# Staging slots for the first block's value-weight pieces in a fused attention and gated-FFN kernel

A Trainium2 kernel in Tile, reviewed for correctness before it was run.

## The reference

~~~python
import numpy as np
import jax
import jax.numpy as jnp
def _softmax(x, axis=-1):
    return jax.nn.softmax(x, axis=axis)
def _gelu(x):
    return jax.nn.gelu(x, approximate=True)
def _silu(x):
    return jax.nn.silu(x)
def _sigmoid(x):
    return jax.nn.sigmoid(x)
def _layernorm(x, axis=-1, eps=1e-05):
    m = jnp.mean(x, axis=axis, keepdims=True)
    v = jnp.var(x, axis=axis, keepdims=True)
    return (x - m) / jnp.sqrt(v + eps)
def _scatter_add(tgt, idx, src, axis=0):
    return tgt.at[idx].add(src)
def _segment_sum(src, seg, n):
    return jax.ops.segment_sum(src, seg, n)
kernel_name = 'mk_prb_d1_jaxref_r2_013e1a'
def setup_inputs(seed: int=0):
    np.random.seed(seed)
    _w = jnp.asarray
    def _L0_attn_setup():
        import jax, jax.numpy as jnp
        import numpy as np
        H = 2048
        D = H // 4
        key = jax.random.key(seed)
        k1, k2, k3, k4, k5 = jax.random.split(key, 5)
        x = jax.random.normal(k1, (4, 2048, H), dtype=jnp.float32)
        s_in = 1.0 / np.sqrt(H)
        Wqkv = jax.random.normal(k2, (H, 3 * D), dtype=jnp.float32) * s_in
        bqkv = jax.random.normal(k3, (3 * D,), dtype=jnp.float32) * 0.01
        Wo = jax.random.normal(k4, (D, H), dtype=jnp.float32) * (1.0 / np.sqrt(D))
        bo = jax.random.normal(k5, (H,), dtype=jnp.float32) * 0.01
        return {'x': x, 'Wqkv': Wqkv, 'bqkv': bqkv, 'Wo': Wo, 'bo': bo}
    _L0_attn_in = _L0_attn_setup()
    def _L0_ffn_setup():
        import jax, jax.numpy as jnp
        import numpy as np
        IN_F = 2048
        OUT_F = 2048
        RANK = 8
        NUM_EXPERTS = 64
        TOP_K = 16
        ROUTER_DIM = 16
        ALPHA = 32
        SCALING = ALPHA / TOP_K
        BOTTLENECK = NUM_EXPERTS * RANK
        key = jax.random.key(seed)
        ks = jax.random.split(key, 5)
        x = jax.random.normal(ks[0], (4, 2048, IN_F), dtype=jnp.float32)
        bound_a = float(np.sqrt(6.0 / IN_F))
        A_w = jax.random.uniform(ks[1], (BOTTLENECK, IN_F), jnp.float32, -bound_a, bound_a)
        B_w = jax.random.normal(ks[2], (OUT_F, BOTTLENECK), dtype=jnp.float32) * 0.02
        Wq_w = jax.random.normal(ks[3], (ROUTER_DIM, IN_F), dtype=jnp.float32) * 0.02
        keys = jax.random.normal(ks[4], (NUM_EXPERTS, ROUTER_DIM), dtype=jnp.float32) * 0.01
        return {'x': x, 'A_w': A_w, 'B_w': B_w, 'Wq_w': Wq_w, 'keys': keys}
    _L0_ffn_in = _L0_ffn_setup()
    _d = {'L0_attn_x': _L0_attn_in['x'], 'L0_attn_Wqkv': _L0_attn_in['Wqkv'], 'L0_attn_bqkv': _L0_attn_in['bqkv'], 'L0_attn_Wo': _L0_attn_in['Wo'], 'L0_attn_bo': _L0_attn_in['bo'], 'L0_ffn_A_w': _L0_ffn_in['A_w'], 'L0_ffn_B_w': _L0_ffn_in['B_w'], 'L0_ffn_Wq_w': _L0_ffn_in['Wq_w'], 'L0_ffn_keys': _L0_ffn_in['keys']}
    _x0 = _d['L0_attn_x']
    _d['L0_attn_x'] = jax.random.normal(jax.random.fold_in(jax.random.key(seed), 1), (2, 2048, 2048), dtype=_x0.dtype)
    del _x0
    return _d
def reference(L0_attn_x, L0_attn_Wqkv, L0_attn_bqkv, L0_attn_Wo, L0_attn_bo, L0_ffn_A_w, L0_ffn_B_w, L0_ffn_Wq_w, L0_ffn_keys):
    def _L0_attn_ref(x, Wqkv, bqkv, Wo, bo):
        import jax, jax.numpy as jnp
        import numpy as np
        H = 2048
        D = H // 4
        B, S, C = x.shape
        d = C // 4
        qkv = jnp.einsum('bsc,cf->bsf', x, Wqkv) + bqkv
        qkv = qkv.reshape(B, S, 3, d)
        q, k, v = (qkv[:, :, 0], qkv[:, :, 1], qkv[:, :, 2])
        scale = 1.0 / jnp.sqrt(jnp.float32(d)).astype(x.dtype)
        attn = jnp.einsum('bqd,bkd->bqk', q, k) * scale
        attn = jax.nn.softmax(attn, axis=-1)
        out = jnp.einsum('bqk,bkd->bqd', attn, v)
        return jnp.einsum('bqd,dc->bqc', out, Wo) + bo
    def _L0_ffn_ref(x, A_w, B_w, Wq_w, keys):
        import jax, jax.numpy as jnp
        import numpy as np
        IN_F = 2048
        OUT_F = 2048
        RANK = 8
        NUM_EXPERTS = 64
        TOP_K = 16
        ROUTER_DIM = 16
        ALPHA = 32
        SCALING = ALPHA / TOP_K
        BOTTLENECK = NUM_EXPERTS * RANK
        q = jnp.einsum('bsd,rd->bsr', x, Wq_w)
        scores = jnp.einsum('bsr,er->bse', q, keys)
        top_vals, top_idx = jax.lax.top_k(scores, TOP_K)
        top_w = jax.nn.softmax(top_vals, axis=-1)
        gate = jnp.sum(jax.nn.one_hot(top_idx, NUM_EXPERTS, dtype=top_w.dtype) * top_w[..., None], axis=-2)
        z = jnp.einsum('bsd,nd->bsn', x, A_w)
        z = z.reshape(*z.shape[:-1], NUM_EXPERTS, RANK)
        z_gated = (z * gate[..., None]).reshape(*z.shape[:-2], BOTTLENECK)
        out = jnp.einsum('bsn,on->bso', z_gated, B_w) * SCALING
        return out
    x = L0_attn_x
    xn = _layernorm(x, axis=-1)
    x = x + _L0_attn_ref(xn, L0_attn_Wqkv, L0_attn_bqkv, L0_attn_Wo, L0_attn_bo) + _L0_ffn_ref(xn, L0_ffn_A_w, L0_ffn_B_w, L0_ffn_Wq_w, L0_ffn_keys)
    return x
_drawn_inputs = setup_inputs
def setup_inputs(seed=0):
    import zlib
    import numpy as np
    out = dict(_drawn_inputs(seed))
    spreads = {}
    factors = {'L0_attn_bqkv': 5.802, 'L0_attn_bo': 5.737}
    for name, (base, spread) in spreads.items():
        noise = np.random.default_rng([zlib.crc32(name.encode()), seed]).standard_normal(out[name].shape)
        drawn = base * np.exp(spread * noise) if base else spread * noise
        out[name] = jnp.asarray(drawn.astype(out[name].dtype))
    for name, factor in factors.items():
        out[name] = (out[name] * factor).astype(out[name].dtype)
    return out
~~~

## The kernel before

This version deadlocked:

~~~text
DeadlockException: Deadlock detected!
Tile qr_4261 (needed by I-4262, InstMemset from kernel.py::242) is waiting for a slot of tag 'qr' (without tag= or offset=, a tile's tag is its name) of pool 'const' (bufs=1); all of that tag's slots are held by qr_873.
Tile ws_446 (needed by I-447, InstDMACopy from kernel.py::214) is waiting for a slot of tag 'B26' of pool 'sb' (bufs=1); all of that tag's slots are held by xh_302.
Tile wh_901 (needed by I-902, InstTensorCopy from kernel.py::93) is waiting for a slot of tag 'G0' of pool 'sb' (bufs=1); all of that tag's slots are held by wh_367.
Tile ws_1040 (needed by I-1041, InstDMACopy from kernel.py::214) is waiting for a slot of tag 'h0' of pool 'sb' (bufs=1); all of that tag's slots are held by ws_899.
Tile ws_1074 (needed by I-1075, InstDMACopy from kernel.py::214) is waiting for a slot of tag 'h1' of pool 'sb' (bufs=1); all of that tag's slots are held by ws_938.
Tile ws_1108 (needed by I-1109, InstDMACopy from kernel.py::214) is waiting for a slot of tag 'h2' of pool 'sb' (bufs=1); all of that tag's slots are held by ws_972.
Tile ws_1140 (needed by I-1141, InstDMACopy from kernel.py::214) is waiting for a slot of tag 'h3' of pool 'sb' (bufs=1); all of that tag's slots are held by ws_1006.
Tile wh_940 (needed by I-941, InstTensorCopy from kernel.py::93) is waiting for a slot of tag 'G1' of pool 'sb' (bufs=1); all of that tag's slots are held by wh_371.
[cut]
~~~

Parts that the change does not touch are left out, as marked.

~~~python
from contextlib import ExitStack
import concourse.bass as bass
import concourse.tile as tile
from concourse import mybir
from concourse.masks import make_identity
from concourse._compat import with_exitstack
F32 = mybir.dt.float32
FR = mybir.dt.float32r
AF = mybir.ActivationFunctionType
ALU = mybir.AluOpType
AX = mybir.AxisListType
PSUM = bass.MemoryType.PSUM
DRAM = bass.MemoryType.DRAM
P = 128
C = 2048
NCH = C // P
D = 512
ND = D // P
NE = 64
RANK = 8
RD = 16
TOPK = 16
T = 512
NT = T // P
VH = (D + RD) // 2
EPS = 1e-5
SCALE = 1.0 / (512.0 ** 0.5)
LOW = -3.0e38
def raw(ap):
    return ap.bitcast(F32)
class Ring:
    def __init__(self, pool, *tags):
        self.pool, self.tags, self.n = pool, tags, 0
    def __call__(self, shape, dtype, name):
# ... lines 35 to 39 left out
        whole = self.pool.tile([shape[0], n], dtype, name=name, tag=t, bufs=1)
# ... lines 41 to 46 left out
PASSES = ((1, 0), (0, 1), (0, 0))
@with_exitstack
def attn_ffn_kernel(ctx: ExitStack, tc, x, xT, wq, wv, wob, bqk, bv, bo, keysT, out):
    nc = tc.nc
    NTOK = x.shape[0]
    SEQ = 2048
    NB = NTOK // T
    BPB = SEQ // T
    NK = SEQ // P
    HC = NCH // 2
    NFP = 6
    dram = ctx.enter_context(tc.tile_pool(name="scratch", bufs=1, space=DRAM))
    const = ctx.enter_context(tc.tile_pool(name="const", bufs=1))
    sb = ctx.enter_context(tc.tile_pool(name="sb", bufs=1))
    psum = ctx.enter_context(tc.tile_pool(name="psum", bufs=1, space=PSUM))
    def big(*js):
        return Ring(sb, *(f"B{j}" for j in js))
    def wide(*js):
        return Ring(sb, *(f"G{j}" for j in js))
    def half(*js):
        return Ring(sb, *(f"H{j}" for j in js))
    def mid(*js):
        return Ring(sb, *(f"h{j}" for j in js))
    order = [(f"B{j}", 1024) for j in range(37)] + [(f"G{j}", 17 * 64) for j in range(10)]
    order += [(f"h{j}", 9 * 64) for j in range(4)] + [(f"H{j}", 512) for j in range(9)]
    for tag, words in order:
        sb.tile([P, words], F32, name=f"slot{tag}", tag=tag, bufs=1)
    banks = list(range(7))
    def acc(n=None):
# ... lines 76 to 78 left out
        return psum.tile([P, T], F32, name="acc", tag=f"acc{n}", bufs=1)
    def misc(shape=None):
        return psum.tile(shape or [P, T], F32, name="misc", tag="misc", bufs=1)
    ident = const.tile([P, P], F32, name="ident")
    make_identity(nc, ident)
    nhalf = const.tile([P, NT], F32, name="nhalf")
# ... lines 85 to 90 left out
        return ctx_
    def split_hi(hi, src):
        return nc.scalar.copy(hi, src)
    def split_lo(lo, src, hi, eng=None):
        return (eng or nc.vector).tensor_tensor(lo, src, raw(hi), ALU.subtract)
    def product(ps, st, mv, first, end, more=False):
        for n, (a_, b_) in enumerate(PASSES):
            last["pe"] = nc.tensor.matmul(
                ps, st(a_), mv(b_), start=first and n == 0, stop=end and n == 2,
                skip_group_check=more,
            )
    def scratch(name, n):
        return [dram.tile([P, 2, T], F32, name=f"{name}{j}") for j in range(n)]
    q_d, k_d = ([scratch(f"{c}_d{i}_", 2) for i in range(NB)] for c in "qk")
    qs_d = [scratch(f"qs_d{j}_", 4) for j in range(NB // 2)]
    kp_d = [
        [dram.tile([P, 2, n, 2, 2, P], F32, name=f"kp_d{kb}_{s}") for s, n in enumerate((2, 2, 2, 1))]
        for kb in range(NB)
    ]
    v_d = [scratch(f"v_d{i}_", NT) for i in range(NB)]
    oz_d = [dram.tile([2, ND, P, T], F32, name=f"oz_d{i}") for i in range(NB)]
    sq_d = [[dram.tile([P, HC * P], F32, name=f"sq_d{k}_{fp}") for fp in range(NFP)] for k in range(4)]
    sv_d = [[dram.tile([P, HC // 2, VH], F32, name=f"sv_d{k}_{g}") for g in range(2)] for k in range(4)]
    tw_d = [[dram.tile([P, 2, 2, T], F32, name=f"tw_d{p}_{kk}") for kk in range(ND)] for p in range(2)]
    def oz_at(i, kind, c):
        return oz_d[i][c // 2, 2 * kind + c % 2]
    pending = []
    def store(dst, src):
        pending.append((dst, src))
    def flush():
        for dst, src in pending:
            last["store"] = nc.sync.dma_start(dst, src)
        pending.clear()
    GROUPS = ((10, 11, 12, 13), (16, 17, 18, 19), (20, 21, 0, 1), (2, 3, 4, 5))
    T_SLOTS = (14, 15, 30, 31, 22, 23, 24, 36, 34, 35, 32, 33)
    XH0 = [s for n in range(3) for s in (GROUPS[3][n + 1], T_SLOTS[8 + n])] + [26, T_SLOTS[11]]
    XH1 = [s for n in range(3) for s in (GROUPS[2][n + 1], T_SLOTS[n])] + [None, T_SLOTS[3]]
    def split_room(at):
        if at is None:
            return [half(k)([P, T], FR, "xh") for k in (7, 8)]
        t = big(at)([P, 2, T], FR, "xh")
        return [t[:, k, :] for k in range(2)]
    r_t = big(*T_SLOTS[4:], *T_SLOTS[:4])
    r_xs = big(*GROUPS[1])
    r_xr = half(6, 7, 8)
    r_mb = big(25, 26)
    r_ev = big(27, 28, 29, 9)
    r_ph = wide(0, 1, 2, 3, 4, 5)
    r_pw = wide(8, 9, 7)
    r_xu = big(6, 7, 8)
    r_xv = wide(6)
    r_yv = mid(2, 3)
    r_vs = mid(0, 1)
    r_wh = wide(0, 1, 2, 3, 4, 5, 6, 7)
    r_ws = mid(0, 1, 2, 3)
    r_g = half(0, 1, 2)
    r_gT = half(3)
    r_qT = half(3)
    r_sc = half(4)
    r_wk = half(5)
    bv_sb = const.tile([P, ND], F32, name="bv_sb")
    kblk = const.tile([P, NT, NE], F32, name="kblk")
    bqk_sb = const.tile([P, 2 * ND], F32, name="bqk_sb")
    def constants():
        nc.sync.dma_start(bqk_sb, bqk)
        nc.sync.dma_start(bv_sb, bv)
        nc.gpsimd.memset(kblk, 0.0)
        for t in range(NT):
            nc.sync.dma_start(kblk[32 * t : 32 * t + RD, t, :], keysT)
    def rstd(dst, var, n):
        ve = const.tile([P, NT], F32, name="ve", bufs=2)
        nc.vector.tensor_scalar(ve[:, :n], var, EPS, None, ALU.add)
        nc.gpsimd.tensor_tensor(dst, ve[:, :n], nhalf[:, :n], ALU.pow)
    def row_stats(mv, xs, parts, st):
        for xt in xs:
            for h in range(xt.shape[1] // 512):
                nc.vector.bn_stats(st[:, parts, :], xt[:, h * 512 : (h + 1) * 512])
                parts += 1
        if parts == 4:
            nc.vector.bn_aggr(mv, st)
        return parts
    def stats_steps(i, r, cols, out):
        v, tiles = {}, {}
        per = C // cols
        def load(k):
            if k < NT * per:
                t, c = divmod(k, per)
                tiles[k] = r([P, cols], F32, "xs")
                r0 = i * T + t * P
                with behind("hi"):
                    nc.scalar.dma_start(tiles[k], x[r0 : r0 + P, c * cols : (c + 1) * cols])
        def rows(k):
            t, c = divmod(k, per)
            if k == 0:
                v["mv"] = const.tile([P, NT, 2], F32, name="mv", bufs=2)
                for n in range(len(r.tags) - 2):
                    load(n)
            if c == 0:
                v["st"] = const.tile([P, 4, 6], F32, name="st6", bufs=2)
                v["parts"] = 0
            load(k + len(r.tags) - 2)
            v["parts"] = row_stats(v["mv"][:, t, :], [tiles[k]], v["parts"], v["st"])
        def chain():
            mr = v["mr"] = const.tile([P, 2, NT], F32, name="mr", bufs=2)
            nc.vector.tensor_copy(mr[:, 0, :], v["mv"][:, :, 0])
            rstd(mr[:, 1, :], v["mv"][:, :, 1], NT)
        def spread_out():
            pt = misc([2 * NT, P])
            nc.tensor.transpose(pt, v["mr"].rearrange("p a t -> p (a t)"), ident)
            ts = const.tile([2 * NT, P], F32, name="ts", bufs=1)
            nc.scalar.copy(ts, pt)
            sd = dram.tile([2 * NT, P], F32, name=f"sd{i}")
            nc.sync.dma_start(sd, ts)
            mb = r_mb([P, 2, T], F32, "mb")
            nc.sync.dma_start(
                mb.rearrange("p a t -> p (a t)"),
                sd.rearrange("a b -> (a b)").unsqueeze(0).to_broadcast([P, 2 * T]),
            )
            out[i] = mb
        return [lambda k=k: rows(k) for k in range(NT * per)] + [chain, spread_out]
    mbs = {}
    def weights_hi(src, shape, ring=None):
        ws = (ring or r_ws)([P, *shape], F32, "ws")
        last["sp"] = nc.sync.dma_start(ws, src)
        wh = r_wh([P, 2, *shape], FR, "wh")
        last["hi"] = split_hi(wh[:, 0], ws)
        return ws, wh
    def weights_lo(ws, wh, eng=None):
        last["dve"] = split_lo(wh[:, 1], ws, wh[:, 0], eng)
        return wh
    def values_out(i, t, h, r, qr, ps, u=None):
        n0 = RD if h == 0 else 0
        at = 0 if h == 0 else VH - RD
        vs = r([P, 2, VH], FR, "vs")
        if u is None:
            v = ps
            if h == 0:
                nc.scalar.copy(qr[:, t, :RD], ps[:, :RD])
        else:
            v = raw(vs[:, 1, :])
            nc.vector.tensor_tensor(v[:, n0:], ps[:, n0:VH], u[:, n0:], ALU.add)
        last["ev"] = split_hi(vs[:, 0, n0:], v[:, n0:VH])
        split_lo(vs[:, 1, n0:], v[:, n0:VH], vs[:, 0, n0:])
        store(v_d[i][t][:, :, at : at + VH - n0], raw(vs[:, :, n0:]))
    def wv_hi(h, c2, ring=None):
        ch, cc = divmod(2 * c2, HC)
        return weights_hi(wv[h, ch, :, cc : cc + 2, :], [2, VH], ring)
    def wv_piece(h, c2):
        return weights_lo(*wv_hi(h, c2))
    def router_in():
        qr = const.tile([P, NT, 32], F32, name="qr", bufs=1)
        nc.gpsimd.memset(qr, 0.0)
        return qr
    def first_block(steps):
        xs0 = [big(j) for j in GROUPS[0] + GROUPS[1]]
        xn = [split_room(at) for at in XH0 + XH1]
        rows, mv = {}, const.tile([P, NT, 2], F32, name="mv", bufs=2)
        rs = const.tile([P, NT], F32, name="rs")
        nm = const.tile([P, NT], F32, name="nm")
        def load(t, cols):
            rows[t] = [xs0[2 * t + c]([P, 1024], F32, "xs") for c in range(2)]
            for c in range(2):
                for h in range(1024 // cols):
                    a = h * cols
                    (nc.scalar if t == 0 and c else nc.sync).dma_start(
                        rows[t][c][:, a : a + cols],
                        x[t * P : (t + 1) * P, c * 1024 + a : c * 1024 + a + cols],
                    )
        def normal(t):
            st = const.tile([P, 4, 6], F32, name="st6", bufs=2)
            row_stats(mv[:, t, :], rows[t], 0, st)
            last["nm"] = nc.vector.tensor_scalar(nm[:, t : t + 1], mv[:, t, 0:1], -1.0, None, ALU.mult)
            rstd(rs[:, t : t + 1], mv[:, t, 1:2], 1)
        def scale(t):
            for n in range(4):
                c, h = divmod(n, 2)
                v = rows[t][c][:, h * 512 : (h + 1) * 512]
                if n < 3:
                    last["row"] = nc.vector.tensor_scalar(
                        v, v, mv[:, t, 0:1], rs[:, t : t + 1], ALU.subtract, ALU.mult
                    )
                else:
                    nc.scalar.activation(v, v, AF.Identity, bias=nm[:, t : t + 1])
                    last["mul"] = nc.scalar.mul(v, v, rs[:, t : t + 1])
        def turn(t, g0=0, g1=NCH // 4):
            sl = slice(t * P, (t + 1) * P)
            for g in range(g0, g1):
                pt = acc((0, 1, 2, 6)[g])
                for j in range(4):
                    c = 4 * g + j
                    k = (c % 8) * P
                    nc.tensor.transpose(pt[:, j * P : (j + 1) * P], rows[t][c // 8][:, k : k + P], ident)
                for part in range(2):
                    for j in range(4):
                        hi, lo = (xn[4 * g + j][a][:, sl] for a in range(2))
                        pj = pt[:, j * P : (j + 1) * P]
                        if part == 0:
                            split_hi(hi, pj)
                        else:
                            last["row"] = split_lo(lo, pj, hi)
        r_w0 = Ring(sb, "h0", "h1", "h2", "h3", "B25", "B26", "B22", "B23")
        def mul(ps, wh, t, c2):
            sl = slice(t * P, (t + 1) * P)
            for cc in range(2):
                c = 2 * c2 + cc
                product(
                    ps[:, :VH], lambda a: xn[c][a][:, sl], lambda b: wh[:, b, cc, :],
                    c == 0, c == NCH - 1,
                )
        N2 = NCH // 2
        warm = half(0)([P, T], mybir.dt.bfloat16, "warm")
        nc.vector.memset(warm, 0.0)
        pw = misc()
        for j in range(25):
            nc.tensor.matmul(pw, warm[:, :P], warm, start=True, stop=True)
        load(0, 512)
        normal(0)
        scale(0)
        wh = []
        def piece():
            wh.append(wv_hi(0, len(wh), r_w0))
        def low(n):
            with behind("row", "nm", "mul"):
                wh[n] = weights_lo(*wh[n], nc.gpsimd if 2 <= n < 5 else None)
        piece()
        piece()
        low(0)
        low(1)
        piece()
        turn(0, 0, 2)
        low(2)
        piece()
        turn(0, 2, 4)
        low(3)
        piece()
        low(4)
        load(1, 1024)
        for n in range(5, N2):
            piece()
        low(5)
        with behind("row"):
            normal(1)
        load(2, 1024)
        ps = []
        for t in range(NT):
            ps.append(acc(3 + t))
            for c2 in range(N2):
                if t + 1 < NT and c2 == 2:
                    scale(t + 1)
                    if t + 2 < NT:
                        with behind("row"):
                            normal(t + 2)
                if t == 0 and c2 == 4:
                    low(6)
                    low(7)
                    load(3, 1024)
                    constants()
                if t + 1 < NT and c2 == 6:
                    with behind("pe"):
                        turn(t + 1)
                mul(ps[t], wh[c2], t, c2)
        qr = router_in()
        for t in range(NT):
            with behind("row"):
                values_out(0, t, 0, r_ev, qr, ps[t])
        flush()
        ps = [acc(t) for t in range(NT)]
        banks[:] = 4, 5, 6, 0, 1, 2, 3
        for c2 in range(N2):
            w = wv_piece(1, c2)
            if c2 == N2 - 1:
                fetch(0)
            for t in range(NT):
                mul(ps[t], w, t, c2)
            with behind("sp", "pe", "dve"):
                for st in steps[c2 : c2 + 1]:
                    st()
        fetch(1)
        for t in range(NT):
            values_out(0, t, 1, r_ev, qr, ps[t])
        return xn, qr
    def router(qr):
        pt = misc([P, P])
        nc.tensor.transpose(pt, qr.rearrange("p t r -> p (t r)"), ident)
        qT = r_qT([P, P], F32, "qT")
        nc.scalar.copy(qT, pt)
        return qT
    def choose(qT):
        psc = misc([P, NT, NE])
        nc.tensor.matmul(
            psc.rearrange("p t e -> p (t e)"), qT, kblk.rearrange("p t e -> p (t e)"),
            start=True, stop=True,
        )
        sc = r_sc([P, NT, NE], F32, "sc")
        nc.scalar.copy(sc, psc)
        wk = r_wk([P, NT, NE], F32, "wk")
        m8 = const.tile([P, NT, 2, 8], F32, name="m8")
        for t in range(NT):
            nc.vector.max(m8[:, t, 0, :], sc[:, t, :])
            nc.vector.match_replace(wk[:, t, :], m8[:, t, 0, :], sc[:, t, :], LOW)
            nc.vector.max(m8[:, t, 1, :], wk[:, t, :])
            nc.vector.match_replace(wk[:, t, :], m8[:, t, 1, :], wk[:, t, :], LOW)
        nc.vector.tensor_tensor(
            sc, sc, m8[:, :, 0, 0:1].to_broadcast([P, NT, NE]), ALU.subtract
        )
        nc.scalar.activation(sc, sc, AF.Exp)
        nc.vector.scalar_tensor_tensor(wk, wk, LOW, sc, ALU.is_equal, ALU.mult)
        sm = const.tile([P, NT], F32, name="sm")
        nc.vector.tensor_reduce(sm, wk, AX.X, ALU.add)
        nc.vector.reciprocal(sm, sm)
        nc.vector.tensor_scalar(sm, sm, 2.0, None, ALU.mult)
        nc.vector.tensor_tensor(
            wk, wk, sm.unsqueeze(2).to_broadcast([P, NT, NE]), ALU.mult
        )
        return wk
    def gates(i, wk):
        pg = misc([P, NT // 2, P])
        for u in range(NT // 2):
            nc.tensor.transpose(
                pg[:, u, :], wk[:, 2 * u : 2 * u + 2, :].rearrange("p t e -> p (t e)"), ident
            )
        gT = r_gT([P, NT // 2, P], F32, "gT")
        nc.scalar.copy(gT, pg)
        gd = dram.tile([NE, RANK, T], F32, name=f"gd{i}")
        for t in range(NT):
            g = gT[NE * (t % 2) : NE * (t % 2 + 1), t // 2, :]
            nc.sync.dma_start(
                gd[:, :, t * P : (t + 1) * P], g.unsqueeze(1).to_broadcast([NE, RANK, P])
            )
        return gd.rearrange("e r t -> (e r) t")
    def gate(gf, n):
        g = r_g([P, T], F32, "g")
        nc.sync.dma_start(g, gf[n * P : (n + 1) * P, :])
        return g
    def feature_out(i, f, ps, gx, u=None, to=None):
        kind, n = divmod(f, ND)
        if kind < 2:
            ev = r_ev([P, T], F32, "ev") if to is None else to
            b = bqk_sb[:, f : f + 1]
            if u is None:
                nc.scalar.activation(ev, ps, AF.Identity, bias=b)
            else:
                nc.vector.scalar_tensor_tensor(ev, ps, b, u, ALU.add, ALU.add)
            store((k_d if kind else q_d)[i][n // 2][:, n % 2, :], ev)
        else:
            zt = r_ev([P, T], F32, "zt") if to is None else to
            if u is None:
                nc.vector.tensor_tensor(zt, ps, gx[n], ALU.mult)
            else:
                nc.vector.tensor_tensor(zt, ps, u, ALU.add)
                nc.gpsimd.tensor_tensor(zt, zt, gx[n], ALU.mult)
            store(oz_at(i, 0, n), zt)
    def four_sums(w00, w01, w10, w11):
        tt = nc.gpsimd.tensor_tensor
        tt(w11, w10, w11, ALU.add)
        tt(w10, w00, w10, ALU.subtract)
        tt(w00, w11, w00, ALU.subtract)
        tt(w01, w01, w00, ALU.subtract)
        return w11, w00, w10, w01
    def value_sums_in(m):
        w = {}
        for fh in range(2):
            for ch in range(2):
                w[fh, ch] = r_ws([P, 2, VH], F32, "ws")
                nc.sync.dma_start(w[fh, ch], wv[fh, ch, :, 2 * m : 2 * m + 2, :])
        return w
    def value_sums(m):
        v = {}
        def load():
            v["w"] = value_sums_in(m)
        def sums():
            w = v["w"]
            v["s"] = four_sums(w[0, 0], w[0, 1], w[1, 0], w[1, 1])
        def out():
            for k, w in enumerate(v["s"]):
                nc.sync.dma_start(sv_d[k][m // 2][:, 2 * (m % 2) : 2 * (m % 2) + 2, :], w)
        return load, sums, out
    PHASES = ("P1", "P2", "P6", "P5", "P3", "P7", "P4")
    WHERE = {"P1": (0, 0), "P2": (0, 1), "P4": (1, 1), "P5": 0, "P6": 1, "P7": 2, "P3": 3}
    PAIRS = range(NB // 2)
    NCP = HC // 2
    xg, tsp, gfs, stat_steps = {}, {}, {}, {}
    ITEMS = {
        ph: ["V", *range(NFP)] if ph in ("P2", "P3") else [*range(NFP), "V"] for ph in PHASES
    }
    MIXED = (0, 2, 4, 1, 3, 5)
    pieces = [
        (0, "F", 2 * p + f1, ch) for p in range(NFP // 2) for ch in range(2) for f1 in range(2)
    ]
    pieces += [(0, ph, h, g) for ph in "QR" for h in range(2) for g in range(2)]
    pieces += [(0, "P3", it, 0) for it in MIXED]
    pieces += [(0, ph, it, 0) for ph in ("P6", "P5", "P7", "P4") for it in range(NFP)]
    pieces += [
        (j, ph, it, g)
        for j in PAIRS[1:] for ph in PHASES for it in ITEMS[ph] for g in range(2 if it == "V" else 1)
    ]
    ready, held = {}, {}
    r_set = {0: big(*GROUPS[0]), 2: big(*T_SLOTS[4:8])}
    def fetch(n):
        if n >= len(pieces):
            return
# ... lines 492 to 623 left out
    XU, YU, XV, YV, WU = {}, {}, {}, {}, {}
    def phase_out(j, ph, it, ps, qr, gx):
        i0, i1 = 2 * j, 2 * j + 1
        if it == "V":
            t_of = [(t, p[:, :VH]) for t, p in enumerate(ps)]
            X_, Y_ = XV, YV
# ... lines 630 to 822 left out
    QO = ("P1", "P7", "P2", "P6", "P4", "P5", "P3")
    NPAIR = NB // 2
    NKS = NK // 2
    ks = {"R": Ring(sb, "B25", "B26", "H7", "H8"), "st": big(27, 28, 29, 9), "n": 2}
    qop, kop = {}, {}
    seq = [(0, "P1")]
# ... lines 829 to 834 left out
    MADE = ("P1", "P2", "P4", "P5", "P7", "P6", "P3")
# ... lines 836 to 875 left out
    KEYS = {}
# ... lines 877 to 963 left out
    PARTS = [(fp, k) for fp in (4, 1, 3, 5) for k in range(2)]
    RINGS = (0, 0, 1, 0, 1, 0, 1, 0)
# ... lines 966 to 979 left out
    L, S_, O = ([lambda n=n, f=f: f(n) for n in range(8)] for f in (part_load, part_sums, part_out))
# ... lines 981 to 1021 left out
    qr1 = const.tile([P, NT, 32], F32, name="qr1", bufs=1)
# ... lines 1023 to 1056 left out
    onesr = const.tile([P, P], FR, name="onesr")
    nc.scalar.copy(onesr, ones)
    NQ = T // 32
    mr32 = const.tile([P, 32], F32, name="mr32")
    with behind("dve"):
        nc.vector.memset(mr32, 0.0)
    mrT = const.tile([P, 32], F32, name="mrT")
    mhl = const.tile([32 + NQ, 32], FR, name="mhl")
    with behind("dve"):
        nc.vector.memset(raw(mhl), 0.0)
    pick = const.tile([32 + NQ, NQ], F32, name="pick")
# ... lines 1068 to 1071 left out
    def unit(blk, m):
        t = free.pop(0)
        tag_of[blk, m] = t
        S[blk, m] = Ring(sb, t)([P, 2, T], F32, "sp")
        return S[blk, m]
    def greatest(blk, m, a):
# ... lines 1078 to 1140 left out
    def maxes(blk):
# ... lines 1142 to 1147 left out
        m16 = const.tile([NQ, 32], F32, name="m16", bufs=2)
# ... lines 1149 to 1240 left out
    STEPS = ("P1", "P2", "P6", "P5", "P3", "P7", "P4")
    TH = 256
    NH = T // TH
    NA = TH // P
    tw, S_, U, xo, bo_bc = {}, {}, {}, {}, {}
    X = {}
# ... lines 1247 to 1389 left out
    NG = NB // 2 * NH
# ... lines 1391 to 1404 left out
    NW = 2 * NK * ND
# ... lines 1406 to 1485 left out
    def slots_of(*tags):
        return Ring(sb, *tags)
    r_wo = slots_of(*kt_[:2])
    r_wo1 = mid(0, 1, 2, 3)
# ... lines 1490 to 1545 left out
def kernel(**inputs):
# ... lines 1547 to 1577 left out
    args = [nc.dram_tensor(k, v.shape, mybir.dt.from_np(v.dtype), kind="ExternalInput").ap() for k, v in data.items()]
    args.append(nc.dram_tensor("out_y", (ntok, C), F32, kind="ExternalOutput").ap())
# ... lines 1580 to 1584 left out
~~~

## The change

The opening block streams eight pieces of the value weights through a ring of staging slots, splits each into a high and a low float32r part, and multiplies them with the normalised, transposed first 512 tokens. The ring borrows slots that are idle at that moment, so that all eight loads can be in flight early. The change gives the sixth piece B24 in place of B26, because B26 now stores one of the transposed activation tiles. Sizes, order and arithmetic stay as they were.

~~~diff
--- before.py
+++ after.py
@@ -287,9 +287,9 @@
                         if part == 0:
                             split_hi(hi, pj)
                         else:
                             last["row"] = split_lo(lo, pj, hi)
-        r_w0 = Ring(sb, "h0", "h1", "h2", "h3", "B25", "B26", "B22", "B23")
+        r_w0 = Ring(sb, "h0", "h1", "h2", "h3", "B25", "B24", "B22", "B23")
         def mul(ps, wh, t, c2):
             sl = slice(t * P, (t + 1) * P)
             for cc in range(2):
                 c = 2 * c2 + cc
~~~

## The check

The check is the build for the chip, then a run in the instruction-level simulator with its race detector on. The run must end, and the outputs must be finite and agree with the reference within bounds. The ways it can end:

A. it passes
B. a data race: two accesses to the same memory (SBUF, PSUM or DRAM) that nothing orders, a PSUM bank conflict among them
C. a semaphore race: a wait that different increments can meet, or an increment or clear that is not ordered with a wait and can change what the wait sees
D. deadlock or hang: instructions wait on each other for ever, whether the build finds the cycle, the simulator stops, or the run times out
E. NaN or inf turns up in an output or on the way
F. wrong values: finite, but they differ from the reference by more than the check allows
G. a read of memory that was never written or still holds another tile's data, or an access out of bounds
H. the build refuses the kernel: no space, an operand or instruction that the hardware rules do not allow, or a check of the builder such as low-precision accumulation
I. the chip stops the program with an error

## The review, before the run

**What blocked before.** `XH0` evaluates to 3, 34, 4, 35, 5, 32, 26, 33, so `xn[6]` lives in B26. The first `turn(0, 0, 2)` writes it, and the later `mul` calls with `c2 == 3` of both value loops read it. The sixth `piece()` then asked for B26 before any of those multiplies could finish, because they need `wh[5]`. That is a true cycle. Counting instruction ids confirms it: `xh_302` is the seventh `xn` tile, and `ws_446` is the sixth staged piece, directly after `load(1, 1024)`.

**Are the other reported waits only consequences?**
- `wh_901` on G0 is the first piece of the second loop. It waits for `wh_367`, which the stalled multiplies read.
- `wh_940` on G1 is the same for the second piece.
- `ws_1040`, `ws_1074`, `ws_1108` and `ws_1140` wait on h0 to h3, whose holders wait for the G slots.
- `qr_4261` waits for `qr_873`, which is written during the blocked value output.

All of these hang on `ws_446`. The report is cut, though, and a second independent cycle later in the program would be hidden behind this one.

**Is B24 free?** The B slots first written in this block, with the h and H slots of the same rings, are:
- `xs0`: 10 to 13 and 16 to 19.
- `XH0`: 3, 34, 4, 35, 5, 32, 26, 33.
- `XH1`: 21, 14, 0, 15, 1, 30, 31, with H7 and H8 for the `None` entry.
- `r_ev`: 27, 28, 29, 9.
- `r_w0`: h0 to h3, 25, 24, 22, 23.

No B number repeats across these lists. B24 otherwise appears in `r_t` and `r_set[2]`, the two shown rings that already hold B22 and B23. The first `fetch` shown comes at the end of the second value loop, well after `low(5)` releases B24. `low(5)` comes before the multiply loop, and `low(6)` and `low(7)` come at `t == 0 and c2 == 4`, before pieces 6 and 7 are read.

**Size.** A piece is 2 × 264 = 528 words. B24 has 1024 words and the h slots have 576.

**Other rings in the block.**
- G0 to G7 hold eight pieces, all last read at t = 3, before the second loop reuses G0.
- The four `r_ev` tiles are stored by `flush()` before the next four are written.
- B25 is free after `low(4)`, before the first `mb` uses it.

**PSUM.** `turn` uses accumulators 0, 1, 2 and 6, and the products of the first value loop use 3 to 6. Accumulator 6 is shared, but `turn(3)` is issued in trip t = 2 and its split copies precede the first product of t = 3. Seven accumulators plus `misc` fill the eight banks the Trainium skill's PSUM page describes. Each product group opens with `start` at `c == 0` and its first pass, and closes at `c == NCH - 1` and its third.

**Races and uninitialised reads.** Tile orders the staging DMA, the ScalarE copy and the VectorE or GpSimd subtraction by the tiles they touch. Both halves of `wh` are written before `mul` reads them. The `behind` scopes name instructions already issued, so they add no backward edge.

**Numerics.** The same bytes go through another address. The three-pass high and low split is untouched.

**Least trusted place.** The lifetime of B26 and of H7/H8 after this block deserves the least trust. `r_mb` is `big(25, 26)`, so its second tile needs `xn[6]` released. `r_xr` is `half(6, 7, 8)`, so it needs `xn[14]` released.

The step ids (ten for the first, nine and ten for the next two) show that this block's statistics use `r_xs` with 1024 columns. Its first eight steps run in the second loop, and the first `mb` goes to B25. The second `mb` belongs to a later block. It should follow the point where the first block's activations are consumed, but that code is left out.

The shifted layout, `GROUPS[3][n + 1]` plus one spare slot, looks designed for that release order. A hidden second deadlock remains the main risk.

Chances: A 0.68, B 0.03, C 0.01, D 0.19, E 0.01, F 0.04, G 0.02, H 0.02, I 0.00.

Forecast: A

## The result

The version passed the check. It also gave the right result on a Trainium2 chip.

## Why

**The pair of versions decides it.** The version before stopped with `ws_446` waiting for B26, held by `xh_302`. The version after differs in one tag of one ring and passes. So that wait was the root of every other wait in the report, those cut off included.

**The cycle that was removed.** `XH0` evaluates to 3, 34, 4, 35, 5, 32, 26, 33, so `xn[6]` lives in B26. In code order the holder comes first: `turn(0, 0, 2)` covers g = 0 and 1, that is c = 0 to 7, and writes `xn[6]`. The waiter comes later. The old ring gave "B26" to its sixth entry, and the sixth piece is the first trip of `for n in range(5, N2):`.

`xn[6]` is released only after its last reader. Its readers include the products with c = 6 for every t of the first value loop, and again in the second loop. No t of the first loop can complete without `wh[5]`, which is split from the sixth piece. The first loop's products with c = 6 themselves use `wh[3]`, but in the second loop those of t = 3 accumulate in `acc3`, which the first loop's t = 0 holds until its sum is complete and read out. So the piece waited for a release that itself needed the piece.

**Why B24 is safe in this block.** The B slots of the block's own tiles, those of `steps` and `fetch` left aside, are these:
- The rows use 10 to 13 and 16 to 19.
- The transposed tiles use 3, 34, 4, 35, 5, 32, 26, 33, 21, 14, 0, 15, 1, 30 and 31.
- The evacuation ring uses 27, 28, 29 and 9.
- The staging ring uses 25, 24, 22 and 23.

No number appears twice. The sixth piece is read only by its `split_hi` and by `low(5)`. `low(5)` stands before the product loop, so the slot frees early.

**Later users of B24.** `T_SLOTS[6]` is 24, so `r_t` and `r_set[2]` both include it. They also include 22 and 23, which this ring already borrowed for the seventh and eighth pieces. The shown calls `fetch(0)` and `fetch(1)` come in and after the second value loop. Most of the body of `fetch` is among the lines left out. The pass shows that no use of B24 there closes a cycle.

**Space.** A piece is 2 × 264 = 528 words. B24 has the same 1024 words as B26, so the swap changes no size.

**Order and numbers.** Tile orders the load, the ScalarE copy and the subtraction by the tile they touch, whichever slot it has. `weights_hi` and `weights_lo` are unchanged, and so is the three-pass `product`. The pass and the right result on the chip agree with that.

**Second uses of B25 and B26.** `r_mb = big(25, 26)` needs the staged piece out of B25 for its first tile and `xn[6]` out of B26 for its second. `low(4)` frees B25 early. The release of B26 follows the last reader of `xn[6]`, part of which may be in lines left out. The pass shows that it works.

**Slips that would break it.**
- Giving the sixth piece any B slot of an `xn` tile that an earlier `turn` wrote would rebuild the same cycle. B26 is the case that ran; the others were not run.
- Giving it B12, which holds the first half of `rows[1]`, looks just as dangerous. `load(1, 1024)` writes that tile before the sixth piece. `turn(1)`, which reads it, is issued at `c2 == 6` of t = 0 under `behind("pe")`, after the products that need `wh[5]`. This assumes that `behind` orders as its name says. Not run.

**Not settled.** The two results do not show which left-out line releases `xn[6]` for the second `mb`, nor how near any later ring is to a deadlock.

## On a chip

The check's race detector also looks for two engines on one PSUM bank with nothing to order them, and the version passed. On silicon such a collision raises an error and can spoil the data, as the Trainium skill's PSUM page says. The chip run gave the right result, which agrees with the pass for the run made.

## The review in hindsight

The review was right. The deciding step evaluated `XH0` and placed the holder against the waiter: "The sixth `piece()` then asked for B26 before any of those multiplies could finish, because they need `wh[5]`." That sentence is loose in one point: the readers of `xn[6]` in the first loop use `wh[3]`, and its readers at t = 3 in the second loop depend on `wh[5]` through `acc3`. The review then traced each other printed wait back to `ws_446`, and listed the B numbers of the block's own tiles to show that B24 is not among the other tiles. The pass agrees with both.

One support was miscounted. "The step ids (ten for the first, nine and ten for the next two) show that this block's statistics use `r_xs` with 1024 columns" has wrong counts for the next two steps. The printed pieces `ws_899`, `ws_938`, `ws_972` and `ws_1006` are 39, 34 and 34 ids apart, and a trip's own tiles, load, splits and products take 29, so the steps take ten, five and five. Those counts do fit a ring of four slots and 1024 columns, but they cannot name the ring, and the caller that builds `steps` is left out.

"Counting instruction ids confirms it" holds: counting back from the printed `wh_367` makes `xh_302` the seventh `xn` tile, and counting on from `wh_371` makes `ws_446` the sixth staged piece. The ring tables say the same: in the printed code only `xn[6]` maps to B26 under the name `xh`, and only the sixth staged piece asks for B26 under the name `ws`.

The 0.19 on a hidden second deadlock was fair, because the report was cut and the later rings were not visible.

## What to carry to other kernels

When a ring borrows slots by tag, write out every tag list live in that phase as plain numbers and look for one that appears twice. For a repeat, find the readers of the tile that is written first and ask whether any of them needs the waiting tile, directly or through a chain of other instructions; if one does and the tag has only one slot (`bufs=1`, as here), the build deadlocks. In a long deadlock report, trace each waiter back to its root before judging a fix: here a one-tag change to the root cleared all of them. Also check the later rings that contain the newly borrowed slot, since the slot must be free again before they first write it.
